# A change to a kernel

A Trainium2 kernel in Tile. Each change is traced through the code before it is run; then its result is given, and at the end why.

## The inputs

From the reference program:

~~~python
kernel_name = 'mk_gnn_resnorm_d1_gnn_r8_36cd62'
_drawn_inputs = setup_inputs
def setup_inputs(seed: int=0):
    np.random.seed(seed)
    _w = jnp.asarray
    def _rec_inputs():
        import jax
        import jax.numpy as jnp
        _gk = jax.random.key(seed)
        x = -0.000202 + 1 * jax.random.normal(jax.random.fold_in(_gk, 1), (12500, 128), jnp.float32)
        _s = jax.random.randint(jax.random.fold_in(_gk, 2), (100000,), 0, 12500, jnp.int32)
        _d = jax.random.randint(jax.random.fold_in(_gk, 3), (100000,), 0, 12500, jnp.int32)
        _loop = jnp.arange(12500, dtype=jnp.int32)
        src = jnp.concatenate([_s, _d, _loop])
        dst = jnp.concatenate([_d, _s, _loop])
        _o = jnp.argsort(dst, stable=True)
        src = src[_o]
        dst = dst[_o]
        edge_attr_128 = -4.21973e-05 + 0.999841 * jax.random.normal(jax.random.fold_in(_gk, 11), (212500, 128), jnp.float32)
        return (x, src, dst, edge_attr_128)
    x, src, dst, edge_attr_128 = _rec_inputs()
    def _L0_gnn_setup():
        import jax, jax.numpy as jnp
        import numpy as np
        NUM_HEADS = 8
        BN_EPS = 1e-05
        ATTN_EPS = 1e-06
        key = jax.random.key(seed)
        N, E, D = (6250, 75000, 128)
        ks = jax.random.split(key, 7)
        s = 1.0 / np.sqrt(D).astype(np.float32)
        return {'x': jax.random.normal(ks[0], (N, D), jnp.float32), 'edge_attr': jax.random.normal(ks[1], (E, D), jnp.float32), 'WQ': jax.random.normal(ks[2], (D, D), jnp.float32) * s, 'WK': jax.random.normal(ks[3], (D, D), jnp.float32) * s, 'WV': jax.random.normal(ks[4], (D, D), jnp.float32) * s, 'WE': jax.random.normal(ks[5], (D, D), jnp.float32) * s, 'bn_gamma': jnp.ones((D,), jnp.float32), 'bn_beta': jnp.zeros((D,), jnp.float32), 'edge_index': jax.random.randint(ks[6], (2, E), 0, N, dtype=jnp.int32)}
    _L0_gnn_all = _L0_gnn_setup()
    _L0_gnn_in = {k: v for k, v in _L0_gnn_all.items() if k in ('WQ', 'WK', 'WV', 'WE', 'bn_gamma', 'bn_beta')}
    del _L0_gnn_all
    return {'x': x, 'src': src, 'dst': dst, 'edge_attr_128': edge_attr_128, 'L0_gnn_WQ': _L0_gnn_in['WQ'], 'L0_gnn_WK': _L0_gnn_in['WK'], 'L0_gnn_WV': _L0_gnn_in['WV'], 'L0_gnn_WE': _L0_gnn_in['WE'], 'L0_gnn_bn_gamma': _L0_gnn_in['bn_gamma'], 'L0_gnn_bn_beta': _L0_gnn_in['bn_beta']}
def setup_inputs(seed=0):
    import zlib
    import numpy as np
    out = dict(_drawn_inputs(seed))
    spreads = {'L0_gnn_bn_gamma': (1.0, 0.2), 'L0_gnn_bn_beta': (0.0, 0.1)}
    factors = {}
    for name, (base, spread) in spreads.items():
        noise = np.random.default_rng([zlib.crc32(name.encode()), seed]).standard_normal(out[name].shape)
        drawn = base * np.exp(spread * noise) if base else spread * noise
        out[name] = jnp.asarray(drawn.astype(out[name].dtype))
    for name, factor in factors.items():
        out[name] = (out[name] * factor).astype(out[name].dtype)
    return out
~~~

## The kernel

This version passes the check below.

~~~python
from contextlib import ExitStack
import concourse.bass as bass
import concourse.tile as tile
from concourse import mybir
from concourse.bass import ds
from concourse._compat import with_exitstack
F32 = mybir.dt.float32
BF16 = mybir.dt.bfloat16
I32 = mybir.dt.int32
AF = mybir.ActivationFunctionType
OP = mybir.AluOpType
AX = mybir.AxisListType
ET = mybir.EngineType
P = 128
H = 8
DH = 16
W = P + H
G = 8
CH = 512
NSLOT = 9
NX = 8
EARLY = 4
RUN = 27
ROWS = 8
FIRST_ROW = 5
ROW_LAG = 3
LAST = [5]
def plan(N, T):
    last = list(LAST)
    n, r = divmod(T - sum(last), G)
    assert n > 1
    if r == 1:
        last[0] += 1
    sizes = [G] * n + [r] * (r > 1) + last
    starts = [sum(sizes[:g]) for g in range(len(sizes))]
    cuts = list(range(0, N - 64, CH)) + [N - 64, N]
    due = {}
    thr = [0.0] * len(sizes)
    for j, c in enumerate(cuts[1:]):
        need = (c + (64 if c < N - CH else 24)) * T
        g = next((g for g, t in enumerate(starts) if t * N >= need), None)
        if g is not None:
            due.setdefault(g, []).append(j)
            thr[g] = float(c)
    return sizes, starts, cuts, due, thr
def row_groups(sizes):
    span = P // ROWS + ROW_LAG
    return list(range(max(FIRST_ROW + span, NX), sizes.count(G), P // ROWS))
@with_exitstack
def gnn_kernel(
    ctx: ExitStack,
    tc: tile.TileContext,
    x: bass.AP,
    xT: bass.AP,
    src: bass.AP,
    rsrc: bass.AP,
    dst: bass.AP,
    dstb: bass.AP,
    eaT: bass.AP,
    wq: bass.AP,
    wk: bass.AP,
    wv: bass.AP,
    we: bass.AP,
    gamma: bass.AP,
    beta: bass.AP,
    thr: bass.AP,
    out: bass.AP,
    slow_only: bool = False,
):
    nc = tc.nc
    N, D = out.shape
    T = src.shape[1]
    NG = dstb.shape[1]
    sizes, starts, cuts, due, _ = plan(N, T)
    NCH = len(cuts) - 1
    assert D == P and NG == len(sizes)
    ctx.enter_context(tc.manual_schedule())
    consts = ctx.enter_context(tc.tile_pool(name="consts", bufs=1))
    dram = ctx.enter_context(tc.tile_pool(name="dram", bufs=1, space=bass.MemoryType.DRAM))
    rows = ctx.enter_context(tc.tile_pool(name="rows", bufs=1))
    lps = ExitStack()
    wp = lps.enter_context(tc.tile_pool(name="work", bufs=2))
    psp = lps.enter_context(tc.tile_pool(name="psum", bufs=1, space=bass.MemoryType.PSUM))
    kvd = dram.tile([N, 2 * P], F32, name="kvd")
    nxg = min(NX, sum(k == G for k in sizes))
    srcs = consts.tile([P, T], I32, name="srcs")
    nc.scalar.dma_start(srcs[:, :nxg * G], src[:, :nxg * G])
    w_kv = consts.tile([P, 2 * P], F32, name="w_kv")
    nc.sync.dma_start(w_kv[:, :P], wk)
    nc.sync.dma_start(w_kv[:, P:], wv)
    hx = consts.tile([P, N + P], F32, name="hx")
    cut = min(RUN * G, sizes.count(G) * G)
    loaded = [0]
    def load_xT(upto):
        while loaded[0] < min(upto, N):
            c = loaded[0]
            n = min(512 if c < 1024 else 1024, N - c)
            nc.sync.dma_start(hx[:, c:c + n], xT[:, c:c + n])
            loaded[0] += n
    load_xT(1024)
    base_i = consts.tile([P, NG], I32, name="base_i")
    rel_i = consts.tile([P, T], I32, name="rel_i")
    rel = rel_i.bitcast(F32)
    w_q = consts.tile([P, P], F32, name="w_q")
    w_e = consts.tile([P, P], F32, name="w_e")
    gb = consts.tile([P, 2], F32, name="gb")
    def load_rest():
        nc.scalar.dma_start(base_i, bass.AP(tensor=dstb.tensor, offset=dstb.offset, ap=[[0, P], [1, NG]]))
        nc.scalar.dma_start(rel_i[:, :cut], dst[:, :cut])
        nc.scalar.dma_start(row_ids, rsrc)
        nc.scalar.dma_start(w_q, wq)
        nc.scalar.dma_start(w_e, we)
        nc.scalar.dma_start(srcs[:, nxg * G:cut], src[:, nxg * G:cut])
    def load_last():
        nc.scalar.dma_start(rel_i[:, cut:], dst[:, cut:])
        nc.scalar.dma_start(srcs[:, cut:], src[:, cut:])
        nc.scalar.dma_start(gb[:, 0:1], gamma)
        nc.scalar.dma_start(gb[:, 1:2], beta)
    io_i = wp.tile([P, 4, P], I32, name="xt", bufs=2)[:, 0, :]
    nc.gpsimd.iota(io_i, pattern=[[1, P]], base=0, channel_multiplier=0)
    pi_i = consts.tile([P, 1], I32, name="pi_i")
    nc.gpsimd.iota(pi_i, pattern=[[0, 1]], base=0, channel_multiplier=1)
    iota = consts.tile([P, P], F32, name="iota")
    nc.vector.tensor_copy(iota, io_i)
    piota = consts.tile([P, 1], F32, name="piota")
    nc.vector.tensor_copy(piota, pi_i)
    ident = consts.tile([P, P], F32, name="ident")
    nc.vector.tensor_scalar(ident, iota, piota, None, op0=OP.is_equal)
    ident_b = consts.tile([P, P], BF16, name="ident_b")
    nc.vector.tensor_copy(ident_b, ident)
    cent = consts.tile([P, P], F32, name="cent")
    nc.vector.tensor_scalar(cent, ident, -1.0 / P, None, op0=OP.add)
    ones = consts.tile([P, 1], F32, name="ones")
    nc.vector.memset(ones, 1.0)
    eps = consts.tile([P, 1], F32, name="eps")
    nc.vector.memset(eps, 1e-5)
    nc.vector.memset(hx[:, N:], 0.0)
    stats = consts.tile([P, NCH, 6], F32, name="stats")
    KV, XG, SLOT, PAIR = {}, {}, {}, {}
    free = list(range(NSLOT))
    pending = list(range(nxg, NG))
    table = [False]
    def slot(i):
        return rows.tile([P, 2 * G * P], F32, name=f"slot{i}")
    def kv_view(g, t):
        SLOT[g] = t[0]
        v = t[1].rearrange("p (g d) -> p g d", d=2 * P)
        KV[g] = lambda a, b, c, n=P: (v[:, a:b, c:c + n] if g not in by_row or b < G else
                                      by_row[g][:, :, c:c + n])
    def gather(out, table, e):
        nc.gpsimd.indirect_dma_start(out=out, out_offset=None, in_=table,
                                     in_offset=bass.IndirectOffsetOnAxis(ap=srcs[:, e:e + 1], axis=0))
    by_row = {g: None for g in row_groups(sizes)}
    fill = {}
    for k, g in enumerate(by_row):
        for i in range(P // ROWS):
            fill[g - ROW_LAG - P // ROWS + i] = (g, k, i)
    row_ids = consts.tile([P // ROWS, len(by_row) * ROWS], I32, name="row_ids")
    def parts(g, a, b):
        return [(a, b - 1), (b - 1, b)] if g in by_row and b == G else [(a, b)]
    def fetch_rows(g, k, i):
        if i == 0:
            by_row[g] = rows.tile([P, 1, 2 * P], F32, name="byrow", bufs=2)
        _, ids = nc.values_load_multi_w_load_instructions(
            row_ids[i:i + 1, k * ROWS:(k + 1) * ROWS], engines=(ET.SP,), min_val=0, max_val=N - 1,
            skip_runtime_bounds_check_because="node ids")
        for p, r in enumerate(ids, i * ROWS):
            nc.sync.dma_start(by_row[g][p:p + 1, 0, :], kvd[ds(r, 1), :])
    def load_kv():
        while free and pending and table[0]:
            g = pending.pop(0)
            i = free.pop(0)
            kv_view(g, (i, slot(i)))
            for j in range(sizes[g] - (g in by_row)):
                gather(KV[g](j, j + 1, 0, 2 * P).rearrange("p a d -> p (a d)"), kvd, starts[g] + j)
    for g in range(nxg):
        if g % 2 == 0:
            PAIR[g // 2] = free.pop(0)
            t = slot(PAIR[g // 2])
        XG[g] = t[:, (g % 2) * G * P:(g % 2 + 1) * G * P].rearrange("p (g d) -> p g d", d=P)
        for j in range(G):
            gather(XG[g][:, j, :], x, g * G + j)
    turn = [0]
    def evac(o, i, act=None):
        turn[0] += 1
        if act or (act is None and turn[0] % 2):
            nc.scalar.activation(o, i, AF.Copy)
        else:
            nc.vector.tensor_copy(o, i)
    def wide():
        t = psp.tile([P, 4, P], F32, name=("ps_e", "ps_q")[turn[0] % 2], bufs=2)
        return t.rearrange("p (a b) d -> p a (b d)", b=2)
    def turned():
        return psp.tile([P, 4, P], F32, name="ps_t", bufs=2)
    XT = {}
    def turn_x(g, a, act=None):
        XT[g, a] = wp.tile([P, 4, P], F32, name="xt", bufs=2)
        ps = turned()
        for j in range(4):
            nc.tensor.transpose(ps[:, j, :], XG[g][:, a + j, :], ident)
        evac(XT[g, a], ps, act)
    def project(g, a, ps_kv, act=None):
        for c in (0, 2):
            ps = ps_kv()
            for j in (0, 1):
                nc.tensor.matmul(ps[:, j, :], XT[g, a][:, c + j, :], w_kv, start=True, stop=True)
            evac(KV[g](a + c, a + c + 2, 0, 2 * P), ps, act)
        if a and (g % 2 or g == nxg - 1):
            free.append(PAIR[g // 2])
            load_kv()
    def within(f, g):
        if 0 <= g < NG:
            f(g)
    runs = []
    for g, k in enumerate(sizes):
        if runs and runs[-1][2] == k and runs[-1][1] - runs[-1][0] < RUN:
            runs[-1][1] = g + 1
        else:
            runs.append([g, g + 1, k])
    def vw(a, r):
        return a[:, starts[r[0]]:starts[r[0]] + (r[1] - r[0]) * r[2]].rearrange("p (g k) -> p g k", k=r[2])
    def bc(a, r):
        return a[:, r[0]:r[1], None].to_broadcast([P, r[1] - r[0], r[2]])
    base_f = consts.tile([P, NG], F32, name="base_f")
    lim = consts.tile([P, NG], F32, name="lim")
    keep = consts.tile([P, NG], F32, name="keep")
    carry = consts.tile([P, NG], F32, name="carry")
    def locate():
        nc.vector.tensor_copy(base_f, base_i)
        nc.vector.tensor_sub(lim[:, :NG - 1], base_f[:, 1:], base_f[:, :NG - 1])
        nc.vector.memset(lim[:, NG - 1:], float(P))
        nc.vector.tensor_scalar(keep, lim, piota, None, op0=OP.is_gt)
        nc.vector.tensor_scalar(carry, lim, piota, None, op0=OP.is_equal)
        nc.vector.tensor_scalar(lim, lim, float(P - 1), None, op0=OP.min)
    def place(r):
        nc.vector.tensor_copy(vw(rel, r), vw(rel_i, r))
        nc.vector.tensor_tensor(vw(rel, r), vw(rel, r), bc(base_f, r), op=OP.subtract)
    mv = consts.tile([P, 2], F32, name="mv")
    ab = consts.tile([P, 2], F32, name="ab")
    def norm_factors():
        nc.vector.bn_aggr(mv, stats)
        nc.scalar.activation(ab[:, 0:1], mv[:, 1:2], AF.Sqrt, bias=eps)
        nc.vector.reciprocal(ab[:, 0:1], ab[:, 0:1])
        nc.vector.tensor_mul(ab[:, 0:1], ab[:, 0:1], gb[:, 0:1])
        nc.vector.tensor_mul(ab[:, 1:2], ab[:, 0:1], mv[:, 0:1])
        nc.vector.tensor_sub(ab[:, 1:2], gb[:, 1:2], ab[:, 1:2])
    def shift_tiles():
        t = rows.tile([P, 4, 2 * P], F32, name="t", bufs=4)
        shift3, rows3 = t[:, 0, :65], t[:65, 1, :P // 2].bitcast(BF16)
        nc.vector.memset(rows3, 0.0)
        nc.vector.memset(shift3, 0.0)
        for r in (0, 32, 64):
            nc.vector.memset(rows3[r:r + 1, :], 1.0)
        return rows3, shift3
    warm = consts.tile([P, 1], F32, name="warm")
    bad = consts.tile([P, len(runs) + 1], F32, name="bad")
    bad_i = consts.tile([1, 1], I32, name="bad_i")
    def check(i):
        if i < len(runs):
            tmp = wp.tile([P, 4, P], F32, name="xt", bufs=2).rearrange("p a b -> p (a b)")[:, :RUN * G] \
                .rearrange("p (g k) -> p g k", k=G)
            r = runs[i]
            v = tmp[:, :r[1] - r[0], :r[2]]
            nc.vector.tensor_tensor(v, vw(rel, r), bc(lim, r), op=OP.is_gt)
            nc.vector.scalar_tensor_tensor(v, vw(rel, r), 0.0, v, op0=OP.is_lt, op1=OP.add,
                                           accum_out=bad[:, i:i + 1])
        elif i == len(runs):
            t, thr_s = (wp.tile([P, 4, P], F32, name="xt", bufs=2).rearrange("p a b -> p (a b)")[0:1, :NG]
                        for _ in range(2))
            assert NG <= 4 * P
            nc.sync.dma_start(thr_s, thr)
            nc.vector.memset(bad[:, i:], 0.0)
            nc.vector.tensor_tensor(t, base_f[0:1, :], thr_s, op=OP.is_lt)
            nc.vector.tensor_reduce(bad[0:1, i:], t, axis=AX.X, op=OP.add)
        elif i == len(runs) + 1:
            t = wp.tile([P, 1], F32, name="bad1", bufs=1)
            nc.vector.tensor_reduce(t, bad, axis=AX.X, op=OP.add)
            if slow_only:
                nc.vector.memset(t, 1.0)
            ps = psp.tile([P, P], F32, name="ps_m", bufs=1)
            nc.tensor.matmul(ps[0:1, 0:1], t, ones, start=True, stop=True)
            nc.vector.tensor_copy(bad_i, ps[0:1, 0:1])
    B4 = 4 * P
    NY = -(-N // B4)
    XR = {}
    todo = list(range(NY))
    def width(i):
        return min(B4, N - i * B4)
    def load_x():
        t = slot(free.pop(0))
        for k in range(4):
            if todo:
                i = todo.pop(0)
                XR[i] = t[:, k * B4:(k + 1) * B4]
                nc.sync.dma_start(XR[i][:, :width(i)], xT[:, i * B4:i * B4 + width(i)])
    EA, OH, OT, Q3, XW, BASE, MSG, QE, EH, OS, AT, AGG, OB = ({} for _ in range(13))
    def nt(g):
        return sizes[g]
    def halves(g):
        n = nt(g)
        return [(0, min(4, n))] + ([(4, n)] if n > 4 else [])
    def load(g):
        n = nt(g)
        EA[g] = wp.tile([P, G, P], F32, name="ea", bufs=3)
        nc.sync.dma_start(EA[g][:, :n, :].rearrange("p a b -> p (a b)"),
                          eaT[:, starts[g] * P:(starts[g] + n) * P])
    def project_main(g):
        half = [rows.tile([P, 4, 2 * P], F32, name="t", bufs=4) for _ in range(2)]
        KV[g] = lambda a, b, c, n=P: half[a // 4][:, a % 4:a % 4 + b - a, c:c + n]
        turn_x(g, 0, True)
        turn_x(g, 4, True)
        yield
        for a in (0, 4):
            project(g, a, lambda: turned().rearrange("p (a b) d -> p a (b d)", b=2), True)
            yield
    def q_window(g):
        b = nc.values_load(base_i[0:1, g:g + 1], engines=(ET.Activation,), min_val=0, max_val=N,
                           skip_runtime_bounds_check_because="a node id")
        BASE[g] = b
        XW[g] = wp.tile([P, P], F32, name="xw", bufs=4)
        nc.scalar.activation(XW[g], hx[:, ds(b, P)], AF.Copy)
    def onehot(g):
        n = nt(g)
        OB[g] = wp.tile([P, G, P], BF16, name="ob", bufs=2)
        nc.vector.tensor_tensor(OB[g][:, :n, :], iota[:, None, :].to_broadcast([P, n, P]),
                                rel[:, starts[g]:starts[g] + n, None].to_broadcast([P, n, P]), op=OP.is_equal)
    def transposes(g):
        n = nt(g)
        OT[g] = wp.tile([P, G, P], BF16, name="ot", bufs=2)
        ps = psp.tile([P, G, P], BF16, name="ps_t", bufs=2)
        for j in range(n):
            nc.tensor.transpose(ps[:, j, :], OB[g][:, j, :], ident_b)
        nc.scalar.activation(OT[g][:, :n, :], ps[:, :n, :], AF.Copy)
    def widen(g):
        n = nt(g)
        OH[g] = wp.tile([P, G, P], F32, name="oh", bufs=2)
        nc.scalar.activation(OH[g][:, :n, :], OB[g][:, :n, :], AF.Copy)
    PQ, QR = {}, {}
    def q_mm(g):
        PQ[g] = psp.tile([P, P], F32, name="ps_m", bufs=1)
        nc.tensor.matmul(PQ[g], XW[g], w_q, start=True, stop=True)
    def q_hi(g):
        Q3[g] = wp.tile([P, 3, P], BF16, name="q3", bufs=2)
        nc.scalar.activation(Q3[g][:, 0, :], PQ[g], AF.Copy, scale=0.25)
    def q_mid(g):
        QR[g] = wp.tile([P, P], F32, name="qr", bufs=1)
        nc.vector.scalar_tensor_tensor(QR[g], PQ[g], 0.25, Q3[g][:, 0, :], op0=OP.mult, op1=OP.subtract)
        nc.scalar.activation(Q3[g][:, 1, :], QR[g], AF.Copy)
    def q_lo(g):
        nc.vector.tensor_sub(Q3[g][:, 2, :], QR[g], Q3[g][:, 1, :])
    def ehqe(g):
        steps = project_main(g) if g < nxg and g not in SLOT else iter(())
        next(steps, None)
        if g:
            within(q_mm, g + 1)
            within(q_hi, g + 1)
        QE[g], EH[g] = [], []
        for i, (a, b) in enumerate(halves(g)):
            if i:
                yield
            next(steps, None)
            eh = psp.tile([P, 4, P], F32, name="ps_e", bufs=2)
            qe = psp.tile([P, 4, P], F32, name="ps_q", bufs=2)
            for j in range(a, b):
                for k in range(3):
                    nc.tensor.matmul(qe[:, j - a, :], OT[g][:, j, :], Q3[g][:, k, :],
                                     start=(k == 0), stop=(k == 2))
            for j in range(a, b):
                nc.tensor.matmul(eh[:, j - a, :], EA[g][:, j, :], w_e, start=True, stop=True)
            QE[g].append(qe)
            EH[g].append(eh)
    PR, SS, RZ = {}, {}, {}
    def products(g):
        PR[g] = wp.tile([P, G, P], F32, name="p", bufs=1)
        for i, (a, b) in enumerate(halves(g)):
            for c, d in parts(g, a, b):
                nc.vector.tensor_tensor(PR[g][:, c:d, :], KV[g](c, d, 0), QE[g][i][:, c - a:d - a, :], op=OP.mult)
        for i, (a, b) in enumerate(halves(g)):
            nc.vector.tensor_tensor(PR[g][:, a:b, :], PR[g][:, a:b, :], EH[g][i][:, :b - a, :], op=OP.mult)
    def scores(g):
        n = nt(g)
        SS[g] = wp.tile([P, G, H], F32, name="s", bufs=1)
        nc.vector.tensor_reduce(SS[g][:, :n, :], PR[g][:, :n, :].rearrange("p t (h d) -> p t h d", d=DH),
                                axis=AX.X, op=OP.add)
    def clip_exp(g):
        n = nt(g)
        nc.vector.tensor_scalar(SS[g][:, :n, :], SS[g][:, :n, :], 5.0, -5.0, op0=OP.min, op1=OP.max)
        MSG[g] = wp.tile([P, G, W], F32, name="msg", bufs=1)
        nc.scalar.activation(MSG[g][:, :n, P:], SS[g][:, :n, :], AF.Exp)
        if g == NG - 1:
            nc.scalar.activation(warm, eps, AF.Sqrt)
    def message(g):
        for a, b in (halves(g) if g < nxg and g not in SLOT else parts(g, 0, sizes[g])):
            nc.vector.tensor_tensor(
                MSG[g][:, a:b, :P].rearrange("p t (h d) -> p t h d", d=DH),
                KV[g](a, b, P).rearrange("p t (h d) -> p t h d", d=DH),
                MSG[g][:, a:b, P:, None].to_broadcast([P, b - a, H, DH]), op=OP.mult)
        if g in SLOT:
            free.append(SLOT[g])
            load_kv()
    def gather_sum(g):
        n = nt(g)
        AGG[g] = psp.tile([P, W], F32, name="ps_a", bufs=1)
        for j in range(n):
            if g and j == n - 1:
                nc.tensor.matmul(AGG[g][0:1, :], carry[:, g - 1:g], OS[g - 1], start=False, stop=False)
            nc.tensor.matmul(AGG[g], OH[g][:, j, :], MSG[g][:, j, :], start=(j == 0), stop=(j == n - 1))
    def sums_out(g):
        OS[g] = wp.tile([P, W], F32, name="os", bufs=2)
        nc.scalar.activation(OS[g], AGG[g], AF.Copy)
    def denom(g):
        RZ[g] = wp.tile([P, H], F32, name="rz", bufs=2)
        nc.vector.tensor_scalar(RZ[g], OS[g][:, P:], 1e-6, None, op0=OP.add)
    def recip(g):
        nc.vector.reciprocal(RZ[g], RZ[g])
    def attn(g):
        AT[g] = wp.tile([P, P], F32, name="at", bufs=1)
        nc.vector.scalar_tensor_tensor(
            AT[g].rearrange("p (h d) -> p h d", d=DH), OS[g][:, :P].rearrange("p (h d) -> p h d", d=DH),
            keep[:, g:g + 1], RZ[g][:, :, None].to_broadcast([P, H, DH]), op0=OP.mult, op1=OP.mult)
    def add_x(g):
        ps = psp.tile([P, P], F32, name="ps_m", bufs=1)
        nc.tensor.matmul(ps, AT[g], ident, start=True, stop=False)
        nc.tensor.matmul(ps, ident, XW[g], start=False, stop=True)
        nc.scalar.activation(hx[:, ds(BASE[g], P)], ps, AF.Copy)
    def bn_part(j):
        nc.vector.bn_stats(stats[:, j, :], hx[:, cuts[j]:cuts[j + 1]])
    NB = -(-N // P)
    def table_rows(b):
        t = rows.tile([P, 4, 2 * P], F32, name="t", bufs=4)
        for q in range(b, min(b + 4, NB), 2):
            ps = wide()
            m = min(2, NB - q)
            for i in range(m):
                n = min(P, N - (q + i) * P)
                nc.tensor.matmul(ps[:n, i, :], hx[:, (q + i) * P:(q + i) * P + n], w_kv, start=True, stop=True)
            fl = min(m, N // P - q)
            if fl:
                evac(t[:, q - b:q - b + fl, :], ps[:, :fl, :])
            if fl < m:
                nc.vector.tensor_copy(t[:n, q - b + fl, :], ps[:n, fl, :])
        full = min(4, N // P - b)
        if full > 0:
            nc.sync.dma_start(kvd[b * P:(b + full) * P, :].rearrange("(c p) d -> p c d", p=P), t[:, :full, :])
        if b + 4 > N // P and N % P:
            r0 = N // P * P
            nc.sync.dma_start(kvd[r0:N, :], t[:N - r0, N // P - b, :])
    NQ = -(-NB // 4)
    early = min(EARLY, nxg)
    piece = {}
    for k in range(2 * early):
        piece.setdefault(3 + k * (NQ - 4) // (2 * early), []).append((k // 2, 4 * (k % 2)))
    steps = [[(locate,)], [(place, runs[0])], [(onehot, 0), (q_window, 0)], [(transposes, 0), (q_mm, 0), (q_hi, 0)],
             [(q_mid, 0)], [(q_lo, 0), (q_window, 1), (onehot, 1)], [(transposes, 1), (q_mm, 1), (q_hi, 1)],
             [(q_mid, 1)], [(q_lo, 1)]]
    first_step = min(NQ // 3, NQ - len(steps))
    for q in range(NQ):
        load_xT((q + 5) * 4 * P)
        if q == 2:
            load_rest()
        for g, a in piece.get(q, []):
            if a == 0:
                i = free.pop(0)
                kv_view(g, (i, slot(i)))
            turn_x(g, a)
        table_rows(4 * q)
        for g, a in piece.get(q, []):
            project(g, a, wide)
        if q == NQ - 4:
            within(load, 0)
        k = q - first_step
        if 0 <= k < len(steps):
            for f, *a in steps[k]:
                f(*a)
    within(q_window, 2)
    table[0] = True
    load_kv()
    within(load, 1)
    within(load, 2)
    widen(0)
    for _ in ehqe(0):
        pass
    done = set()
    first_check, every = NG // 8, max(1, NG // (2 * len(runs) + 4))
    assert first_check + every * (len(runs) + 1) < NG
    for g in range(NG + 1):
        within(load, g + 3)
        if g in fill:
            fetch_rows(*fill[g])
        within(sums_out, g - 1)
        halves_left = ehqe(g + 1) if g + 1 < NG else iter(())
        next(halves_left, None)
        within(products, g)
        within(scores, g)
        within(denom, g - 1)
        within(clip_exp, g)
        for _ in halves_left:
            pass
        within(recip, g - 1)
        within(q_mid, g + 2)
        within(attn, g - 1)
        within(widen, g + 1)
        within(onehot, g + 2)
        within(transposes, g + 2)
        within(q_lo, g + 2)
        within(message, g)
        if g == 2:
            load_last()
        for r in runs[1:]:
            if g == max(0, r[0] - 10):
                place(r)
        if g >= first_check and (g - first_check) % every == 0:
            check((g - first_check) // every)
        while free and todo and not pending:
            load_x()
        within(add_x, g - 1)
        within(q_window, g + 3)
        within(gather_sum, g)
        if g == NG // 2:
            three = shift_tiles()
        if g == NG - 2:
            flag = [nc.values_load(bad_i[0:1, 0:1], min_val=0, max_val=1 << 20,
                                   skip_runtime_bounds_check_because="a count")]
        for j in due.get(g, []):
            bn_part(j)
            done.add(j)
    for j in range(NCH):
        if j not in done:
            bn_part(j)
    norm_factors()
    lps.close()
    with tc.If(flag[0] != 0):
        any_order(tc, N, T, hx, xT, src, dst, eaT, w_q, w_e, kvd, dram, ident, stats, cuts)
        norm_factors()
    fin = ctx.enter_context(tc.tile_pool(name="fin", bufs=3))
    fps = ctx.enter_context(tc.tile_pool(name="fps", bufs=8, space=bass.MemoryType.PSUM))
    Y, PY, V = {}, {}, {}
    pairs = [[i] for i in range(min(2, NY))] + [list(range(i, min(i + 2, NY))) for i in range(2, NY - 1, 2)]
    if pairs[-1][-1] < NY - 1:
        pairs.append([NY - 1])
    if len(pairs[-1]) > 1 and width(NY - 1) < B4:
        pairs[-1:] = [[NY - 2], [NY - 1]]
    def blocks(i):
        n = width(i)
        return [(k, min(P, n - k * P)) for k in range(-(-n // P))]
    rows3, shift3 = three
    nc.vector.tensor_copy(shift3[:, 0:65:32], ab[:, 1:2].to_broadcast([P, 3]))
    row_ps = fps.tile([P, 4, P], F32, name="ps_y", bufs=8)[:65, 0, :]
    nc.tensor.matmul(row_ps, shift3, cent, start=True, stop=True)
    row = fin.tile([65, P], BF16, name="row", bufs=1)
    rest = fin.tile([65, P], F32, name="rest", bufs=1)
    def shift_row():
        nc.vector.tensor_copy(row, row_ps)
        nc.vector.tensor_sub(rest, row_ps, row)
        nc.vector.tensor_copy(row[32:33], rest[32:33])
        nc.vector.tensor_copy(row[64:65], rest[64:65])
        nc.vector.tensor_sub(row[64:65], rest[64:65], row[64:65])
    def residual(i):
        c, n = i * B4, width(i)
        Y[i] = fin.tile([P, B4], F32, name="y", bufs=6)
        y, h = Y[i][:, :n], hx[:, c:c + n]
        if i in on_vector:
            nc.vector.scalar_tensor_tensor(y, h, ab[:, 0:1], XR[i][:, :n], op0=OP.mult, op1=OP.add)
        else:
            eng = nc.gpsimd if i else nc.vector
            eng.tensor_scalar(y, h, ab[:, 0:1], ab[:, 1:2], op0=OP.mult, op1=OP.add)
            eng.tensor_tensor(y, y, XR[i][:, :n], op=OP.add)
        if i == 0:
            shift_row()
    def centred(i):
        PY[i] = fps.tile([P, 4, P], F32, name="ps_y", bufs=8)
        whole = i in on_vector
        if whole:
            nc.tensor.matmul(PY[i], rows3, row[:, None, :].to_broadcast([65, 4, P]), start=True, stop=False)
        for k, m in blocks(i):
            nc.tensor.matmul(PY[i][:m, k, :], Y[i][:, k * P:k * P + m], cent, start=not whole,
                             stop=(k == 3 or not whole))
    def variance(p):
        v = fin.tile([P, 2, 4, 2], F32, name="v", bufs=4)
        V[p[0]] = v
        sq = fin.tile([P, P], F32, name="sq")
        if blocks(p[-1])[-1][1] < P:
            nc.vector.memset(v, 1.0)
        for h, i in enumerate(p):
            if i in by_stats:
                bn = fin.tile([P, 4, 6], F32, name="bn", bufs=2)
                for k in range(4):
                    nc.vector.bn_stats(bn[:, k, :], PY[i][:, k, :])
                for k in range(4):
                    nc.vector.bn_aggr(v[:, h, k, :], bn[:, k, :])
            else:
                for k, m in blocks(i):
                    nc.scalar.activation(sq[:m], PY[i][:m, k, :], AF.Square, scale=P ** -0.5,
                                         accum_out=v[:m, h, k, 1:2])
        nc.scalar.activation(spread(p), spread(p), AF.Sqrt, bias=eps)
    def spread(p):
        nb = len(blocks(p[-1]))
        return V[p[0]][:, :len(p), :nb, 1]
    def scaled(p):
        v = V[p[0]]
        nc.vector.reciprocal(spread(p), spread(p))
        o = fin.tile([P, 2, 4, P], F32, name="o")
        for h, i in enumerate(p):
            bl = blocks(i)
            c, fb = i * B4, sum(m == P for _, m in bl)
            if fb:
                nc.vector.tensor_tensor(o[:, h, :fb, :], PY[i][:, :fb, :],
                                        v[:, h, :fb, 1:2].to_broadcast([P, fb, P]), op=OP.mult)
                nc.sync.dma_start(out[c:c + fb * P, :].rearrange("(c p) d -> p c d", p=P), o[:, h, :fb, :])
            for k, m in bl[fb:]:
                nc.vector.tensor_scalar(o[:m, h, k, :], PY[i][:m, k, :], v[:m, h, k, 1:2], None, op0=OP.mult)
                nc.sync.dma_start(out[c + k * P:c + k * P + m, :], o[:m, h, k, :])
    on_vector = {i for i in range(2, NY, 2) if width(i) == B4}
    by_stats = {i for i in range(5, NY, 8) if width(i) == B4}
    for i in range(len(pairs) + 4):
        for f, k in ((residual, i), (centred, i - 1), (variance, i - 1), (scaled, i - 2)):
            if 0 <= k < len(pairs):
                if f in (residual, centred):
                    for c in pairs[k]:
                        f(c)
                else:
                    f(pairs[k])
def any_order(tc, N, T, hx, xT, src, dst, eaT, w_q, w_e, kvd, dram, ident, stats, cuts):
    nc = tc.nc
    NB = -(-N // P)
    qd = dram.tile([NB * P + P, P], F32, name="qd")
    acc = dram.tile([NB * P + P, W], F32, name="acc")
    with tc.tile_pool(name="ao", bufs=1) as ap, \
            tc.tile_pool(name="ao_ps", bufs=1, space=bass.MemoryType.PSUM) as pp:
        nc.sync.dma_start(hx[:, :N], xT)
        zero = ap.tile([P, W], F32, name="zero")
        nc.vector.memset(zero, 0.0)
        for b in range(NB + 1):
            nc.sync.dma_start(acc[b * P:(b + 1) * P, :], zero)
            qs = ap.tile([P, P], F32, name="qs", bufs=2)
            if b < NB:
                n = min(P, N + P - b * P)
                ps = pp.tile([P, P], F32, name="ps_q", bufs=2)
                nc.tensor.matmul(ps[:n], hx[:, b * P:b * P + n], w_q, start=True, stop=True)
                nc.vector.tensor_copy(qs[:n], ps[:n])
            else:
                nc.vector.memset(qs, 0.0)
            nc.sync.dma_start(qd[b * P:(b + 1) * P, :], qs)
        si = ap.tile([P, 1], I32, name="si")
        di = ap.tile([P, 1], I32, name="di")
        df = ap.tile([P, 1], F32, name="df")
        ea = ap.tile([P, P], F32, name="ea1")
        kv = ap.tile([P, 2 * P], F32, name="kv1")
        qe = ap.tile([P, P], F32, name="qe1")
        ac = ap.tile([P, W], F32, name="ac1")
        sel = ap.tile([P, P], F32, name="sel")
        s = ap.tile([P, H], F32, name="s1")
        msg = ap.tile([P, W], F32, name="msg1")
        with tc.For_i(0, T) as t:
            nc.sync.dma_start(si, src[:, ds(t, 1)])
            nc.sync.dma_start(di, dst[:, ds(t, 1)])
            nc.sync.dma_start(ea, eaT[:, ds(t * P, P)])
            nc.gpsimd.indirect_dma_start(out=kv, out_offset=None, in_=kvd,
                                         in_offset=bass.IndirectOffsetOnAxis(ap=si[:, :1], axis=0))
            nc.gpsimd.indirect_dma_start(out=qe, out_offset=None, in_=qd,
                                         in_offset=bass.IndirectOffsetOnAxis(ap=di[:, :1], axis=0))
            nc.gpsimd.indirect_dma_start(out=ac, out_offset=None, in_=acc,
                                         in_offset=bass.IndirectOffsetOnAxis(ap=di[:, :1], axis=0))
            nc.vector.tensor_copy(df, di)
            dt = pp.tile([P, P], F32, name="ps_d")
            nc.tensor.transpose(dt, df.to_broadcast([P, P]), ident)
            nc.vector.tensor_scalar(sel, dt, df, None, op0=OP.is_equal)
            eh = pp.tile([P, P], F32, name="ps_e1")
            nc.tensor.matmul(eh, ea, w_e, start=True, stop=True)
            nc.vector.scalar_tensor_tensor(qe, qe, 0.25, kv[:, :P], op0=OP.mult, op1=OP.mult)
            nc.vector.tensor_tensor(qe, qe, eh, op=OP.mult)
            nc.vector.tensor_reduce(s, qe.rearrange("p (h d) -> p h d", d=DH), axis=AX.X, op=OP.add)
            nc.vector.tensor_scalar(s, s, 5.0, -5.0, op0=OP.min, op1=OP.max)
            nc.scalar.activation(msg[:, P:], s, AF.Exp)
            nc.vector.tensor_tensor(
                msg[:, :P].rearrange("p (h d) -> p h d", d=DH), kv[:, P:].rearrange("p (h d) -> p h d", d=DH),
                msg[:, P:, None].to_broadcast([P, H, DH]), op=OP.mult)
            sm = pp.tile([P, W], F32, name="ps_s")
            nc.tensor.matmul(sm, sel, msg, start=True, stop=True)
            nc.vector.tensor_add(ac, ac, sm)
            nc.gpsimd.indirect_dma_start(out=acc, out_offset=bass.IndirectOffsetOnAxis(ap=di[:, :1], axis=0),
                                         in_=ac, in_offset=None)
        for b in range(NB):
            n = min(P, N - b * P)
            a = ap.tile([P, W], F32, name="a", bufs=2)
            nc.sync.dma_start(a, acc[b * P:(b + 1) * P, :])
            r = ap.tile([P, H], F32, name="r", bufs=2)
            nc.vector.tensor_scalar(r, a[:, P:], 1e-6, None, op0=OP.add)
            nc.vector.reciprocal(r, r)
            at = ap.tile([P, P], F32, name="at1", bufs=2)
            nc.vector.tensor_tensor(
                at.rearrange("p (h d) -> p h d", d=DH), a[:, :P].rearrange("p (h d) -> p h d", d=DH),
                r[:, :, None].to_broadcast([P, H, DH]), op=OP.mult)
            ps = pp.tile([P, P], F32, name="ps_q", bufs=2)
            nc.tensor.transpose(ps, at, ident)
            nc.vector.tensor_add(hx[:, b * P:b * P + n], hx[:, b * P:b * P + n], ps[:, :n])
        for j in range(len(cuts) - 1):
            nc.vector.bn_stats(stats[:, j, :], hx[:, cuts[j]:cuts[j + 1]])
def lay_out(x, src, dst, edge_attr_128, L0_gnn_WQ, L0_gnn_WK, L0_gnn_WV, L0_gnn_WE, L0_gnn_bn_gamma,
            L0_gnn_bn_beta):
    import numpy as np
    x, src, dst, ea = (np.asarray(a) for a in (x, src, dst, edge_attr_128))
    N, E = x.shape[0], src.shape[0]
    T = -(-E // P)
    sizes, starts, _, _, thr = plan(N, T)
    def tiles(a, fill):
        p = np.full((T * P,), fill, np.int32)
        p[:E] = a
        return np.ascontiguousarray(p.reshape(T, P).T)
    sp = tiles(src, 0)
    rsrc = [sp[:, starts[g] + G - 1].reshape(P // ROWS, ROWS) for g in row_groups(sizes)]
    eaT = np.zeros((P, T * P), np.float32)
    eaT[:, :E] = ea.T
    return {
        "x": np.ascontiguousarray(x),
        "xT": np.ascontiguousarray(x.T),
        "src": sp,
        "rsrc": np.ascontiguousarray(np.concatenate(rsrc, axis=1)),
        "dst": tiles(dst, N),
        "dstb": np.ascontiguousarray(dst[None, [t * P for t in starts]]),
        "eaT": eaT,
        "wq": np.asarray(L0_gnn_WQ), "wk": np.asarray(L0_gnn_WK),
        "wv": np.asarray(L0_gnn_WV), "we": np.asarray(L0_gnn_WE),
        "gamma": np.asarray(L0_gnn_bn_gamma).reshape(P, 1),
        "beta": np.asarray(L0_gnn_bn_beta).reshape(P, 1),
        "thr": np.asarray([thr], np.float32),
    }
def kernel(**inputs):
    import numpy as np
    import concourse.bacc as bacc
    from concourse.bass_utils import run_bass_kernel_spmd
    N = np.asarray(inputs["x"]).shape[0]
    arrays = lay_out(**inputs)
    nc = bacc.Bacc("TRN2", target_bir_lowering=False, num_devices=1)
    args = [nc.dram_tensor(k, a.shape, mybir.dt.from_np(a.dtype), kind="ExternalInput").ap()
            for k, a in arrays.items()]
    args.append(nc.dram_tensor("out", (N, P), F32, kind="ExternalOutput").ap())
    with tile.TileContext(nc) as tc:
        gnn_kernel(tc, *args)
    r = run_bass_kernel_spmd(nc, [arrays], core_ids=[0])
    return r.results[0]["out"]
~~~

## The check

Each version is built for the chip and then run in the instruction-level simulator with its race detector on. The run must end, and the outputs must be finite and agree with the reference within bounds. A version can fail by a data race, a semaphore race, a deadlock, NaN or inf, wrong values, a read of memory that it has not written, or a refusal by the build. The simulator fills memory that was never written with NaN and refuses most reads of bytes that still belong to an earlier tile. Tile gives a tile its slot at its first write; tiles of one tag take their slots in the order in which the code first writes them, while other ready work may be reordered; a deadlock over slots is found when the kernel is built.

## Change 1, to the kernel above

~~~diff
--- before.py
+++ after.py
@@ -12,6 +12,7 @@
 AX = mybir.AxisListType
 ET = mybir.EngineType
 P = 128
+EP = 127
 H = 8
 DH = 16
 W = P + H
@@ -118,11 +119,12 @@
         nc.scalar.dma_start(gb[:, 1:2], beta)
     io_i = wp.tile([P, 4, P], I32, name="xt", bufs=2)[:, 0, :]
     nc.gpsimd.iota(io_i, pattern=[[1, P]], base=0, channel_multiplier=0)
-    pi_i = consts.tile([P, 1], I32, name="pi_i")
+    small = consts.tile([P, 5], F32, name="small")
+    pi_i = small[:, 0:1].bitcast(I32)
     nc.gpsimd.iota(pi_i, pattern=[[0, 1]], base=0, channel_multiplier=1)
     iota = consts.tile([P, P], F32, name="iota")
     nc.vector.tensor_copy(iota, io_i)
-    piota = consts.tile([P, 1], F32, name="piota")
+    piota = small[:, 1:2]
     nc.vector.tensor_copy(piota, pi_i)
     ident = consts.tile([P, P], F32, name="ident")
     nc.vector.tensor_scalar(ident, iota, piota, None, op0=OP.is_equal)
@@ -130,9 +132,9 @@
     nc.vector.tensor_copy(ident_b, ident)
     cent = consts.tile([P, P], F32, name="cent")
     nc.vector.tensor_scalar(cent, ident, -1.0 / P, None, op0=OP.add)
-    ones = consts.tile([P, 1], F32, name="ones")
+    ones = small[:, 2:3]
     nc.vector.memset(ones, 1.0)
-    eps = consts.tile([P, 1], F32, name="eps")
+    eps = small[:, 3:4]
     nc.vector.memset(eps, 1e-5)
     nc.vector.memset(hx[:, N:], 0.0)
     stats = consts.tile([P, NCH, 6], F32, name="stats")
@@ -147,9 +149,11 @@
         v = t[1].rearrange("p (g d) -> p g d", d=2 * P)
         KV[g] = lambda a, b, c, n=P: (v[:, a:b, c:c + n] if g not in by_row or b < G else
                                       by_row[g][:, :, c:c + n])
+    for i in range(NSLOT):
+        nc.vector.memset(slot(i), 0.0)
     def gather(out, table, e):
-        nc.gpsimd.indirect_dma_start(out=out, out_offset=None, in_=table,
-                                     in_offset=bass.IndirectOffsetOnAxis(ap=srcs[:, e:e + 1], axis=0))
+        nc.gpsimd.indirect_dma_start(out=out[:EP], out_offset=None, in_=table,
+                                     in_offset=bass.IndirectOffsetOnAxis(ap=srcs[:EP, e:e + 1], axis=0))
     by_row = {g: None for g in row_groups(sizes)}
     fill = {}
     for k, g in enumerate(by_row):
@@ -252,7 +256,7 @@
         for r in (0, 32, 64):
             nc.vector.memset(rows3[r:r + 1, :], 1.0)
         return rows3, shift3
-    warm = consts.tile([P, 1], F32, name="warm")
+    warm = small[:, 4:5]
     bad = consts.tile([P, len(runs) + 1], F32, name="bad")
     bad_i = consts.tile([1, 1], I32, name="bad_i")
     def check(i):
@@ -260,16 +264,17 @@
             tmp = wp.tile([P, 4, P], F32, name="xt", bufs=2).rearrange("p a b -> p (a b)")[:, :RUN * G] \
                 .rearrange("p (g k) -> p g k", k=G)
             r = runs[i]
-            v = tmp[:, :r[1] - r[0], :r[2]]
-            nc.vector.tensor_tensor(v, vw(rel, r), bc(lim, r), op=OP.is_gt)
-            nc.vector.scalar_tensor_tensor(v, vw(rel, r), 0.0, v, op0=OP.is_lt, op1=OP.add,
-                                           accum_out=bad[:, i:i + 1])
+            v = tmp[:EP, :r[1] - r[0], :r[2]]
+            if i == 0:
+                nc.vector.memset(bad, 0.0)
+            nc.vector.tensor_tensor(v, vw(rel, r)[:EP], bc(lim, r)[:EP], op=OP.is_gt)
+            nc.vector.scalar_tensor_tensor(v, vw(rel, r)[:EP], 0.0, v, op0=OP.is_lt, op1=OP.add,
+                                           accum_out=bad[:EP, i:i + 1])
         elif i == len(runs):
             t, thr_s = (wp.tile([P, 4, P], F32, name="xt", bufs=2).rearrange("p a b -> p (a b)")[0:1, :NG]
                         for _ in range(2))
             assert NG <= 4 * P
             nc.sync.dma_start(thr_s, thr)
-            nc.vector.memset(bad[:, i:], 0.0)
             nc.vector.tensor_tensor(t, base_f[0:1, :], thr_s, op=OP.is_lt)
             nc.vector.tensor_reduce(bad[0:1, i:], t, axis=AX.X, op=OP.add)
         elif i == len(runs) + 1:
@@ -701,23 +706,28 @@
     import numpy as np
     x, src, dst, ea = (np.asarray(a) for a in (x, src, dst, edge_attr_128))
     N, E = x.shape[0], src.shape[0]
-    T = -(-E // P)
+    T = -(-E // EP)
     sizes, starts, _, _, thr = plan(N, T)
     def tiles(a, fill):
-        p = np.full((T * P,), fill, np.int32)
-        p[:E] = a
-        return np.ascontiguousarray(p.reshape(T, P).T)
+        p = np.full((T, P), fill, np.int32)
+        q = np.full((T * EP,), fill, np.int32)
+        q[:E] = a
+        p[:, :EP] = q.reshape(T, EP)
+        return np.ascontiguousarray(p.T)
     sp = tiles(src, 0)
     rsrc = [sp[:, starts[g] + G - 1].reshape(P // ROWS, ROWS) for g in row_groups(sizes)]
-    eaT = np.zeros((P, T * P), np.float32)
-    eaT[:, :E] = ea.T
+    eq = np.zeros((T * EP, P), np.float32)
+    eq[:E] = ea
+    eaT = np.zeros((P, T, P), np.float32)
+    eaT[:, :, :EP] = eq.reshape(T, EP, P).transpose(2, 0, 1)
+    eaT = eaT.reshape(P, T * P)
     return {
         "x": np.ascontiguousarray(x),
         "xT": np.ascontiguousarray(x.T),
         "src": sp,
         "rsrc": np.ascontiguousarray(np.concatenate(rsrc, axis=1)),
         "dst": tiles(dst, N),
-        "dstb": np.ascontiguousarray(dst[None, [t * P for t in starts]]),
+        "dstb": np.ascontiguousarray(dst[None, [t * EP for t in starts]]),
         "eaT": eaT,
         "wq": np.asarray(L0_gnn_WQ), "wk": np.asarray(L0_gnn_WK),
         "wv": np.asarray(L0_gnn_WV), "we": np.asarray(L0_gnn_WE),
~~~

### Trace

1. The diff, hunk by hunk.
- `EP = 127` is a new constant.
- `pi_i`, `piota`, `ones`, `eps` and `warm` become columns 0 to 4 of one F32 tile `small` `[128, 5]`; `pi_i` is an I32 bitcast.
- A new loop runs `nc.vector.memset(slot(i), 0.0)` for tags `slot0` to `slot8` in pool `rows` (`bufs=1`).
- `gather` writes `out[:EP]` with indices `srcs[:EP, e:e + 1]`.
- `check(i)` works on partitions 0 to 126, and the memset of `bad` moves to `i == 0` and covers the whole tile.
- `lay_out` puts 127 edges in each tile, pads row 127 (src 0, dst N, zero edge attributes), sets `T = -(-E // EP)` and takes `dstb` at `t * EP`.

2. The counts. E = 212500 and 127 × 1673 = 212471, so T = 1674 (1661 before). In `plan`, `divmod(1674 - 5, 8)` gives n = 208, r = 5, so sizes are 208 eights, then 5, then 5, and NG = 210. The runs are seven of 27 groups, one of 19 and one of two fives: 9 runs. `first_check` = 26 and `every` = 210 // 22 = 9; 26 + 9 × 10 = 116 < 210, so the assertion holds. The largest `dstb` index is 1669 × 127 = 211963 < 212500. `eaT` has T × 128 columns, matching `load`. `srcs` and `rel_i` each grow by 52 bytes per partition, while `small` replaces five tiles.

3. The tile `small`. Does each column have a writer before its reader? `nc.gpsimd.iota(pi_i, ...)` writes column 0 and `tensor_copy(piota, pi_i)` reads it into column 1. The two memsets write columns 2 and 3, and `activation(warm, eps, AF.Sqrt)` reads column 3 into column 4. Offsets 0, 4, 8, 12 and 16 bytes are multiples of 4. All operands are in SBUF, so the GpSimd iota is legal, and `ones` remains a `[128, 1]` F32 moving operand. Every read here follows its write.

4. The tile `bad`, `[128, 10]`. `check(0)` at g = 26 clears all of it on VectorE before the first `accum_out=bad[:EP, 0:1]`. Checks 1 to 8 write their columns on partitions 0 to 126, and check 9 writes `bad[0:1, 9:]`. Check 10 reads all 128 partitions; partition 127 holds the zeros of that memset. Both SBUF inputs of each sliced instruction start at partition 0. The removed memset's column is covered by the new one.

5. The padded row as a value. `dst` is N at partition 127, so `rel` = 12500 − base. For most groups this exceeds 127 and the one-hot row is all zero. For the last groups it can fall below 128; it then selects window row N − base, which `add_x` writes to `hx` column N, outside `cuts` and outside `out`. Excluding the row from `check` keeps the flag at zero. The arithmetic is right provided the K and V values at partition 127 are finite, because a zero one-hot weight does not cancel a NaN.

6. Which tile does the new memset write? `slot(i)` is a function: `return rows.tile([P, 2 * G * P], F32, name=f"slot{i}")`. Each call creates a new tile of that tag. The loop creates nine tiles, writes each once on all 128 partitions, 8192 bytes per partition, and keeps no reference to them. Each takes its tag's single slot at the memset and is released once the memset ends, as it has no other accessor. No cycle over slots arises from this, since the memsets wait on nothing held by later tiles.

7. The first gathers. `nxg` = min(8, 208) = 8. For g = 0: `PAIR[0] = free.pop(0)` = 0 and `t = slot(0)`, a second tile of tag `slot0`. `XG[0]` is columns 0 to 1023 of `t` and `XG[1]` columns 1024 to 2047. Groups 2, 4 and 6 take new tiles of `slot1`, `slot2` and `slot3`. Each `gather(XG[g][:, j, :], x, g * G + j)` now writes `out[:127]`, partitions 0 to 126. Who writes partition 127 of `t`? The gathers are the only writers of these tiles in the printed code. The bytes at partition 127 were last written under the earlier tile of the tag, the one the memset cleared.

8. The first read. NB = 98, NQ = 25 and `early` = 4. For k = 0, `piece` key 3 + 0 = 3 holds (0, 0). At q = 3 the loop calls `kv_view(0, (4, slot(4)))` and then `turn_x(0, 0)`, which issues `nc.tensor.transpose(ps[:, j, :], XG[g][:, a + j, :], ident)`. The operand `XG[0][:, 0, :]` spans partitions 0 to 127. Partition 127, columns 0 to 127, was never written under this tile's name. The Trainium skill ("TensorE: Matmul & The Clock Gate") describes a transpose as a matmul with the data as one operand, so the whole operand is read. The bytes are zeros in memory, but they belong to the released memset tile, and the simulator refuses most reads of bytes that still belong to an earlier tile. This access is on the unconditional path and occurs on every schedule.

9. Could the indirect DMA fail earlier, at the build? It is issued from GpSimd as before, with 127 destination partitions and 127 indices, both starting at partition 0. The Trainium skill ("DMA: Bandwidth & Descriptors") gives 127 partitions as a shape that DMAs run with, and states the semaphore total as 16 for SWDGE whatever the shape. For an indirect gather of 127 rows in particular the Trainium skill does not say. The indices `srcs[:127, e]` for e up to 63 come from the first load of 64 columns.

10. The remaining slots. Groups 0 to 3 fill their KV tiles by `evac` on all 128 partitions. From g = 8, `load_kv` calls `kv_view(g, (i, slot(i)))`, again a new tile, gathers 127 partitions, and `products` reads `KV[g](c, d, 0)` on 128 partitions, as does `message`. That is the same fault, met later. `fetch_rows` writes all 128 partitions of `byrow` over 16 steps of 8 rows, with node 0 in the padded row, which is valid. `load_x` writes full partitions. `any_order` reads full columns of `src` and `dst`; dst = N indexes `qd` and `acc`, which have 12672 rows.

11. Weighing. Steps 2 to 5 close: the layout, the assertions, `small` and `bad` are consistent. The memsets of step 6 clear the memory under tiles that are released at once, so they do not count as writes to the tiles that the gathers fill. The first fault, certain on every schedule, is the transpose in `turn_x(0, 0)` at q = 3 reading partition 127 of the second `slot0` tile; the reads in `products(8)` come second. A build refusal of the 127-row gather is possible but has no rule behind it. The forecast is a refused read of bytes that belong to an earlier tile.

Verdict before the run: it reads memory that it has not written, or goes out of bounds (chance of passing: 6 in 100).

### Result

The version read memory that it had not written, or went out of bounds.

~~~text
RuntimeError: Attempt to read data for sbuf tensor slot8_782 (id: 92) accessed memory that's potentially conflicting with
  - slot8_118 (line 146, id: 29)
~~~

## Trying a fix

Steps 6 and 10 found it: slot8_118 (line 146, id 29) is the cleared tile of tag slot8, and slot8_782 (id 92) is likely group 8's tile, whose partition 127 no gather writes. The repair keeps one cleared tile per tag for all uses.

~~~diff
--- before.py
+++ after.py
@@ -143,6 +143,7 @@
     pending = list(range(nxg, NG))
     table = [False]
+    held = [rows.tile([P, 2 * G * P], F32, name=f"slot{i}") for i in range(NSLOT)]
     def slot(i):
-        return rows.tile([P, 2 * G * P], F32, name=f"slot{i}")
+        return held[i]
     def kv_view(g, t):
         SLOT[g] = t[0]
~~~

Each memset now writes the same tile that the gathers fill, so partition 127 holds zeros, or finite projections left by groups 0 to 3. The nine tags keep their sizes. Reuse now rests on byte overlap inside one tile instead of a release; every reader still stands before the next gather in the code, so no cycle arises. A fault hidden behind the first one, such as wrong values from the padding, remains the main risk. Chance of passing: 86 in 100.

The patched version passed the check.

The run confirms that one cleared tile per tag closes the refused read and that no second fault stood behind it in the simulator; the patched version was not run on a chip. It does not show which instruction made the refused read, and tying `slot8_782` to group 8 stays a guess. The patch quiets the check and changes no value that is read: partition 127 now belongs to the tile that is read, but by the code it held finite values before the patch as well. The 127-edge layout and the memsets are kept.

## Why change 1 failed

The rule comes from the check: most reads of bytes last written under an earlier tile are refused, whatever they hold. Before the change `gather` wrote all 128 partitions of each new tile, so no byte that was read depended on an earlier one.

By the code, only the checker objects: each tag has one slot, partition 127 keeps finite values after the memset, and the padded row reaches no output node (not run on a chip).

The trace in hindsight. Steps 6 and 10 hold the cause. The site was ranked wrongly. Step 11, "The first fault, certain on every schedule, is the transpose in `turn_x(0, 0)`", is false: the message names `slot8`, not `slot0`. Step 8's refusal of that transpose did not happen, although the transpose precedes the table rows that group 8's gathers need; the message does not say why it went through. Step 11's "the reads in `products(8)` come second" falls with it: no refusal came before that of the `slot8` tile. In the patched version the transpose, too, reads a partition cleared under its own tile. The results settle step 9's doubt: the 127-row gather builds. The counts of step 2 recount correctly.

To carry over. When a change narrows a gather or DMA to fewer partitions, list every later read of that same tile and check that it is narrowed too, or that the rest of the tile is written under the same tile. A memset through a helper that calls `tile()` afresh writes a different tile, and most of those reads are refused all the same.
